# A change to a kernel

A Trainium2 kernel in Tile for eight cores. Each change is traced through the code before it is run; then its result is given, and at the end why.

## The inputs

From the reference program:

~~~python
kernel_name = 'mk_adj_resnorm_d1_adj_r2_b3974e'
_drawn_inputs = setup_float32
def setup_float32(seed: int=0):
    np.random.seed(seed)
    _w = jnp.asarray
    def _rec_inputs():
        import jax
        import jax.numpy as jnp
        _gk = jax.random.key(0)
        x = -0.0002928 + 1 * jax.random.normal(jax.random.fold_in(_gk, 1), (2048, 512), jnp.float32)
        _w = (1.0 + jnp.arange(2048, dtype=jnp.float32)) ** (-0.5)
        _w = _w / _w.mean()
        _pij = jnp.clip(0.00195312 * _w[:, None] * _w[None, :], 0.0, 1.0)
        _a = jax.random.uniform(jax.random.fold_in(_gk, 2), (2048, 2048)) < _pij
        _af = _a.astype(jnp.float32)
        adj = _af
        return (x, adj)
    x, adj = _rec_inputs()
    def _L0_gnn_setup():
        import jax, jax.numpy as jnp
        import numpy as np
        N = 2048
        D_IN = 512
        H = 16
        DH = D_IN // H
        ALPHA = 0.2
        MASK_VAL = -65500.0
        key = jax.random.key(0)
        ks = jax.random.split(key, 7)
        x = jax.random.normal(ks[0], (N, D_IN), dtype=jnp.float32)
        adj = jax.random.randint(ks[1], (N, N), 0, 2).astype(jnp.float32)
        s = 1.0 / np.sqrt(D_IN)
        W_seq = jax.random.normal(ks[2], (D_IN, D_IN), dtype=jnp.float32) * s
        a1 = jax.random.normal(ks[3], (DH,), dtype=jnp.float32) / np.sqrt(DH)
        a2 = jax.random.normal(ks[4], (DH,), dtype=jnp.float32) / np.sqrt(DH)
        W_out = jax.random.normal(ks[5], (D_IN, D_IN), dtype=jnp.float32) * s
        b_out = jax.random.normal(ks[6], (D_IN,), dtype=jnp.float32) * 0.01
        return {'x': x, 'adj': adj, 'W_seq': W_seq, 'a1': a1, 'a2': a2, 'W_out': W_out, 'b_out': b_out}
    _L0_gnn_all = _L0_gnn_setup()
    _L0_gnn_in = {k: v for k, v in _L0_gnn_all.items() if k in ('W_seq', 'a1', 'a2', 'W_out', 'b_out')}
    del _L0_gnn_all
    return {'x': x, 'adj': adj, 'L0_gnn_W_seq': _L0_gnn_in['W_seq'], 'L0_gnn_a1': _L0_gnn_in['a1'], 'L0_gnn_a2': _L0_gnn_in['a2'], 'L0_gnn_W_out': _L0_gnn_in['W_out'], 'L0_gnn_b_out': _L0_gnn_in['b_out']}
def setup_float32(seed=0):
    import zlib
    import numpy as np
    out = dict(_drawn_inputs(seed))
    spreads = {}
    factors = {'L0_gnn_b_out': 7.183}
    for name, (base, spread) in spreads.items():
        noise = np.random.default_rng([zlib.crc32(name.encode()), seed]).standard_normal(out[name].shape)
        drawn = base * np.exp(spread * noise) if base else spread * noise
        out[name] = jnp.asarray(drawn.astype(out[name].dtype))
    for name, factor in factors.items():
        out[name] = (out[name] * factor).astype(out[name].dtype)
    return out
def setup_inputs():
    return {k: jnp.asarray(v).astype(jnp.bfloat16) for k, v in setup_float32(0).items()}
~~~

## The kernel

This version passes the check below.

~~~python
import concourse.bass as bass
import concourse.tile as tile
from concourse import mybir
from concourse.libnrt import PhysicalAddress, get_dma_mask_from_physical, logical_to_physical_core_id
from concourse.masks import make_identity
A = mybir.AluOpType
ACT = mybir.ActivationFunctionType
AX = mybir.AxisListType
ET = mybir.EngineType
BF = mybir.dt.bfloat16
F32 = mybir.dt.float32
G8 = [list(range(8))]
NJ = 16
NI = 16
W33 = 33
W67 = 67
BANKS = ((0, 6), (6, 11), (11, 16))
NACT = (0, 0, 1, 1, 1, 1, 1, 1, 1, 2, 1, 2, 1, 2, 2, 1)
HALF = 5
def bank(it):
    b = 0 if it < 6 else 1 if it < 11 else 2
    return b, it - BANKS[b][0]
def input_shard_spec():
    return {"L0_gnn_W_seq": (None, ("core_a", "core_b", "hbm"))}
def kernel(tc, ins, outs):
    nc = tc.nc
    x, adj = ins["x"], ins["adj"]
    out = outs[0]
    with (
        tc.sbuf_pool(name="const", bufs=1) as cp,
        tc.sbuf_pool(name="keep", bufs=1) as kp,
    ):
        w = cp.tile([128, 4, 64], BF, name="w")
        nc.scalar.dma_start(out=w[:], in_=ins["L0_gnn_W_seq"].rearrange("(k p) c -> p k c", p=128))
        a12 = cp.tile([128, 2, 32], BF, name="a12")
        nc.scalar.dma_start(out=a12[:, 0, :], in_=ins["L0_gnn_a1"][:].partition_broadcast(128))
        nc.scalar.dma_start(out=a12[:, 1, :], in_=ins["L0_gnn_a2"][:].partition_broadcast(128))
        nc.scalar.preload_act_table_set("natural_log_exp_and_others")
        wo = kp.tile([128, 4, 512], BF, name="wo")
        bo = cp.tile([1, 512], BF, name="bo")
        xn = kp.tile([128, 2, 512], BF, name="xn")
        hid = kp.tile([128, NI, 64], BF, name="hid")
        hall = kp.tile([128, 2, 8, 64], BF, name="hall")
        ones = cp.tile([128, 256], BF, name="ones")
        nc.vector.memset(ones[:], 1.0)
        ident = cp.tile([128, 128], BF, name="ident")
        make_identity(nc, ident[:])
        eps = cp.tile([128, 1], F32, name="eps")
        nc.gpsimd.memset(eps[:], 1e-5)
        with (
            tc.sbuf_pool(name="big", bufs=1) as bp,
            tc.sbuf_pool(name="mm", bufs=6) as mpool,
            tc.sbuf_pool(name="pm", bufs=3) as ppool,
            tc.psum_pool(name="work", bufs=2) as wk,
        ):
            xT = bp.tile([128, 4, 2048], BF, name="xT")
            aT = bp.tile([128, NJ, 2048], BF, name="aT")
            ih_ = [slice(0, 1024), slice(1024, 2048)]
            for k in range(0, 4, 2):
                nc.sync.dma_start_transpose(xT[:, k:k + 2, ih_[0]], x[ih_[0], k * 128:(k + 2) * 128])
            nc.sync.dma_start_transpose(aT[:, 0:2, ih_[0]], adj[ih_[0], 0:256])
            for k in range(0, 4, 2):
                nc.sync.dma_start_transpose(xT[:, k:k + 2, ih_[1]], x[ih_[1], k * 128:(k + 2) * 128])
            nc.sync.dma_start_transpose(aT[:, 0:2, ih_[1]], adj[ih_[1], 0:256])
            for c in range(2, NJ, 2):
                nc.sync.dma_start_transpose(aT[:, c:c + 2, :], adj[:, c * 128:(c + 2) * 128])
            nc.sync.dma_start(out=wo[:], in_=ins["L0_gnn_W_out"].rearrange("(k p) c -> p k c", p=128))
            nc.sync.dma_start(out=bo[:], in_=ins["L0_gnn_b_out"][None, :])
            pid = nc.sync.partition_id()
            nc.sync.dma_start(out=xn[:], in_=x[bass.ds(pid * 256, 256), :].rearrange("(g p) f -> p g f", p=128))
            wa = cp.tile([128, 4, 4], BF, name="wa")
            prod = cp.tile([128, 2, 8, 32], F32, name="prod")
            waf = cp.tile([128, 2, 8], F32, name="waf")
            wv = w[:].rearrange("p k (h d) -> p (k h) d", d=32)
            for s in range(2):
                eng = nc.vector if s == 0 else nc.gpsimd
                eng.tensor_tensor(
                    out=prod[:, s], in0=wv, in1=a12[:, s, None, :].to_broadcast([128, 8, 32]), op=A.mult)
            for s in range(2):
                nc.vector.tensor_reduce(out=waf[:, s], in_=prod[:, s], axis=AX.X, op=A.add)
                nc.vector.tensor_copy(
                    out=wa[:, :, s * 2:(s + 1) * 2], in_=waf[:, s].rearrange("p (k h) -> p k h", h=2))
            R = bp.tile([128, 2, 2, 1024], BF, name="R")
            G = [cp.tile([128, 8, 2], F32, name=f"G{i}") for i in range(2)]
            nG = [cp.tile([128, 8, 2], F32, name=f"nG{i}") for i in range(2)]
            Fx = [cp.tile([128, 8, 2], F32, name=f"F{i}") for i in range(2)]
            VF = [bp.tile([128, 4, 2, W33], BF, name=f"VF{i}") for i in range(4)]
            VE = [bp.tile([128, 4, W67], BF, name=f"VE{i}") for i in range(4)]
            for q in range(4):
                nc.gpsimd.memset(VE[q][:, :, 0], 1.0)
            smax = cp.tile([128, 2], F32, name="smax")
            cu = cp.tile([128, 2 * W33], BF, name="cu")
            em = cp.tile([128, NI], F32, name="em")
            Us = bp.tile([128, NI, 2 * W33], BF, name="Us")
            rec = cp.tile([128, NI, 2], F32, name="rec")
            Ms, Ps = {}, {}
            def keyside_mm(ps, i, ks):
                for k in ks:
                    for c in range(8):
                        nc.tensor.matmul(ps[:, c, :], xT[:, k, (i * 8 + c) * 128:(i * 8 + c + 1) * 128], wa[:, k, :],
                                         start=(k == 0 and c == 0), stop=(k == 3), skip_group_check=True)
            def keyside_act(ps, i):
                nc.scalar.activation(out=G[i][:], in_=ps[:, :, 2:4], func=ACT.Exp, scale=0.8)
                nc.scalar.activation(out=Fx[i][:], in_=ps[:, :, 2:4], func=ACT.Exp, scale=0.2)
                nc.gpsimd.tensor_scalar(out=nG[i][:], in0=G[i][:], scalar1=-1.0, scalar2=None, op0=A.mult)
            def keyside_max(ps, i):
                nc.vector.tensor_reduce(out=smax[:, i:i + 1], in_=ps[:], axis=AX.XY, op=A.max,
                                        apply_absolute_value=True)
            def values_mm(pv, q):
                for c in range(4):
                    for k in range(4):
                        nc.tensor.matmul(pv[:, c].rearrange("p h d -> p (h d)"),
                                         xT[:, k, (q * 4 + c) * 128:(q * 4 + c + 1) * 128], w[:, k, :],
                                         start=(k == 0), stop=(k == 3))
            def values_dve(pv, q):
                fs = Fx[q // 2][:, (q % 2) * 4:(q % 2) * 4 + 4, :]
                nc.vector.tensor_tensor(out=VF[q][:, :, :, 0:32], in0=pv[:],
                                        in1=fs[:, :, :, None].to_broadcast([128, 4, 2, 32]), op=A.mult)
            def values_pool(q):
                sl = slice((q % 2) * 4, (q % 2) * 4 + 4)
                nc.gpsimd.tensor_copy(out=VF[q][:, :, :, 32], in_=Fx[q // 2][:, sl, :])
                nc.gpsimd.tensor_tensor(out=VE[q][:, :, 1:].rearrange("p c (h w) -> p c h w", w=W33), in0=VF[q][:],
                                        in1=G[q // 2][:, sl, :, None].to_broadcast([128, 4, 2, W33]), op=A.mult)
            def new_m(c):
                if c not in Ms:
                    Ms[c] = mpool.tile([128, 2, 2, 1024], BF, name="M")
                return Ms[c]
            def new_p(c):
                if c not in Ps:
                    Ps[c] = ppool.tile([128, 2, 2, 1024], BF, name="P")
                return Ps[c]
            def max_op(c, h, halves):
                M = new_m(c)
                o = M[:, :, h, :] if len(halves) == 2 else M[:, halves[0], h, :]
                r = R[:, :, h, :] if len(halves) == 2 else R[:, halves[0], h, :]
                if h < NACT[c]:
                    nc.scalar.activation(out=o, in_=r, func=ACT.Relu, bias=nG[c // 8][:, c % 8, h:h + 1], scale=1.0)
                else:
                    nc.vector.tensor_scalar(out=o, in0=r, scalar1=G[c // 8][:, c % 8, h:h + 1], scalar2=None, op0=A.max)
            def max_act(c, halves=(0, 1)):
                for h in range(NACT[c]):
                    max_op(c, h, halves)
            def max_dve(c, halves=(0, 1)):
                for h in (1, 0):
                    if h >= NACT[c]:
                        max_op(c, h, halves)
            def mask(eng, c, ih, hs):
                a, b = hs[0], hs[-1] + 1
                if b - a == 1:
                    eng.tensor_tensor(out=new_p(c)[:, ih, a, :], in0=Ms[c][:, ih, a, :], in1=aT[:, c, ih_[ih]], op=A.mult)
                else:
                    eng.tensor_tensor(out=new_p(c)[:, ih, a:b], in0=Ms[c][:, ih, a:b],
                                      in1=aT[:, c, None, ih_[ih]].to_broadcast([128, 2, 1024]), op=A.mult)
            RQ = [(1, 0), (1, 1), (0, 0), (0, 1)]
            def r_mm(rps, ih, n, ks):
                h, f = RQ[n]
                o = ih * 1024 + f * 512
                for k in ks:
                    nc.tensor.matmul(rps[n][:], wa[:, k, h:h + 1].to_broadcast([128, 128]), xT[:, k, o:o + 512],
                                     start=(k == 0), stop=(k == 3))
            def r_exp(rps, ih, n):
                h, f = RQ[n]
                nc.scalar.activation(out=R[:, ih, h, f * 512:(f + 1) * 512], in_=rps[n][:], func=ACT.Exp, scale=-0.8)
            with tc.manual_schedule(engines={ET.PE, ET.DVE, ET.Activation, ET.Pool}):
                with tc.psum_pool(name="pro", bufs=6) as pro:
                    dm = pro.tile([128, 512], F32, name="pp")
                    for _ in range(18):
                        nc.tensor.matmul(dm[:, 0:256], ones[:, 0:128], ones[:], start=True, stop=True)
                    rps = [pro.tile([128, 512], F32, name="pp") for _ in range(4)]
                    kps = wk.tile([128, 8, 4], F32, name="wkps")
                    for ks in ((0, 1), (2, 3)):
                        r_mm(rps, 0, 0, ks)
                        r_mm(rps, 0, 1, ks)
                        keyside_mm(kps, 0, ks)
                    for n in (2, 3):
                        r_mm(rps, 0, n, range(4))
                    r_exp(rps, 0, 0)
                    r_exp(rps, 0, 1)
                    keyside_act(kps, 0)
                    r_exp(rps, 0, 2)
                    r_exp(rps, 0, 3)
                    pv = wk.tile([128, 4, 2, 32], F32, name="wkps")
                    values_mm(pv, 0)
                    max_op(0, 1, (0,))
                    mask(nc.gpsimd, 0, 0, (1,))
                    keyside_max(kps, 0)
                    for c in range(1, HALF):
                        max_op(c, 1, (0,))
                    mask(nc.gpsimd, 1, 0, (1,))
                    max_op(0, 0, (0,))
                    max_op(1, 0, (0,))
                    mask(nc.vector, 0, 0, (0,))
                    values_dve(pv, 0)
                    values_pool(0)
                    mask(nc.vector, 1, 0, (0,))
                    for c in range(2, HALF):
                        max_act(c, (0,))
                    rps = [pro.tile([128, 512], F32, name="pp") for _ in range(4)]
                    kps1 = wk.tile([128, 8, 4], F32, name="wkps")
                    for n in range(4):
                        r_mm(rps, 1, n, (0, 1))
                    keyside_mm(kps1, 1, (0, 1))
                    for n in range(4):
                        r_mm(rps, 1, n, (2, 3))
                    keyside_mm(kps1, 1, (2, 3))
                    for n in range(4):
                        r_exp(rps, 1, n)
                    keyside_act(kps1, 1)
                with tc.psum_pool(name="acc", bufs=1, reuse_waits="tile") as accp:
                    Uacc = [accp.tile([128, n - m, 2, W33], F32, name=f"U{i}") for i, (m, n) in enumerate(BANKS)]
                    Aacc = [accp.tile([128, n - m, W67], F32, name=f"A{i}") for i, (m, n) in enumerate(BANKS)]
                    Ah = [a[:, :, 1:].rearrange("p i (h w) -> p i h w", w=W33) for a in Aacc]
                    def adj_ve(c):
                        n = 1 + NACT[c] * W33
                        rhs = VE[c // 4][:, c % 4, 0:n] if n > 1 else ones[:, 0:1]
                        for it in range(NI):
                            b, o = bank(it)
                            nc.tensor.matmul(Aacc[b][:, o, 0:n], aT[:, c, it * 128:(it + 1) * 128],
                                             rhs, start=(c == 0 and o == 0), stop=False, skip_group_check=True)
                    def acc_mm(acc, src, c, its, first):
                        for it in its:
                            b, o = bank(it)
                            for h in range(2):
                                nc.tensor.matmul(acc[b][:, o, h, :],
                                                 src[c][:, it // 8, h, (it % 8) * 128:(it % 8 + 1) * 128],
                                                 VF[c // 4][:, c % 4, h, :], start=(first and o == 0 and h == 0),
                                                 stop=False, skip_group_check=True)
                    def u_mm(c):
                        acc_mm(Uacc, Ms, c, range(NI), c == 0)
                    def a_mm(c):
                        acc_mm(Ah, Ps, c, range(NI), False)
                    for c in range(NJ):
                        last = c == NJ - 1
                        if c < 10:
                            adj_ve(c)
                        elif c < 13:
                            adj_ve(2 * c - 10)
                            adj_ve(2 * c - 9)
                        if c == 0:
                            for e in range(HALF):
                                max_op(e, 1, (1,))
                            for e in range(2):
                                max_op(e, 0, (1,))
                            for e in range(2, HALF):
                                max_act(e, (1,))
                            keyside_max(kps1, 1)
                        for e in (c + 1,) if c < 11 else (12, 13) if c == 11 else (14, 15) if c == 12 else ():
                            if e >= HALF:
                                max_act(e)
                                max_dve(e)
                        if c < NJ - 1:
                            mask(nc.gpsimd, c, 1, (1,))
                        if c >= 2:
                            mask(nc.vector, c, 0, (0, 1))
                        if c == 12:
                            for b, (m, n) in enumerate(BANKS):
                                nc.vector.tensor_scalar(out=em[:, m:n], in0=Aacc[b][:, :, 0], scalar1=0.0,
                                                        scalar2=None, op0=A.is_equal)
                        mask(nc.vector, c, 1, (0,) if c < NJ - 1 else (0, 1))
                        if c in (1, 4, 6):
                            q = (1, 4, 6).index(c) + 1
                            pv = wk.tile([128, 4, 2, 32], F32, name="wkps")
                            values_mm(pv, q)
                            values_dve(pv, q)
                            values_pool(q)
                        if c < 13:
                            u_mm(c)
                        elif c == 13:
                            u_mm(13)
                            u_mm(14)
                        if c >= 1:
                            a_mm(c - 1)
                        if c == 13:
                            u_mm(15)
                        if c == 9:
                            cps = wk.tile([128, 2 * W33], F32, name="wkps")
                            order = [j for j in sorted(range(NJ), key=lambda j: -NACT[j]) if NACT[j]]
                            for j in order:
                                n = NACT[j] * W33
                                nc.tensor.matmul(cps[:, 0:n], ones[:, 0:128], VE[j // 4][:, j % 4, 1:1 + n],
                                                 start=(j == order[0]), stop=(j == order[-1]), skip_group_check=True)
                        if c == 10:
                            nc.gpsimd.memset(hall[:, 0, 0, 0:1], 0.0)
                        if c == 11:
                            nc.vector.tensor_scalar(out=cu[:], in0=cps[:], scalar1=1.0 / 64, scalar2=None, op0=A.mult)
                            nc.vector.scalar_tensor_tensor(out=cu[64:128], in0=cps[64:128], scalar=1.0 / 64,
                                                           in1=cu[64:128], op0=A.mult, op1=A.subtract)
                        if c == 12:
                            for it in range(NI):
                                b, o = bank(it)
                                nc.tensor.matmul(Uacc[b][:, o].rearrange("p h d -> p (h d)"), ones[:, 0:128], cu[:],
                                                 start=False, stop=False, skip_group_check=True)
                    for it in range(NI):
                        b, o = bank(it)
                        nc.scalar.activation(out=Us[:, it, :], in_=Uacc[b][:, o].rearrange("p h w -> p (h w)"),
                                             func=ACT.Copy, scale=em[:, it:it + 1])
                    for it in range(NI):
                        b, o = bank(it)
                        nc.tensor.matmul(Aacc[b][:, o, 1:], ident[:], Us[:, it, :],
                                         start=False, stop=False, skip_group_check=True)
                    acc_mm(Ah, Ps, NJ - 1, range(NI), False)
                    for b, (m, n) in enumerate(BANKS):
                        nc.vector.reciprocal(out=rec[:, m:n], in_=Ah[b][:, :, :, 32])
                        nc.vector.tensor_tensor(out=hid[:, m:n].rearrange("p i (h d) -> p i h d", d=32),
                                                in0=Ah[b][:, :, :, 0:32],
                                                in1=rec[:, m:n, :, None].to_broadcast([128, n - m, 2, 32]), op=A.mult)
        with (
            tc.sbuf_pool(name="tail", bufs=1, reuse_waits="tile") as bp,
            tc.psum_pool(name="fin", bufs=1, reuse_waits="tile") as dp_,
        ):
            yo = [bp.tile([128, 512], BF, name=f"yo{g}") for g in range(2)]
            po = [[dp_.tile([128, 256], F32, name=f"po{g}{f}") for f in range(2)] for g in range(2)]
            cs = [slice(0, 256), slice(256, 512)]
            for g in range(2):
                for f in range(2):
                    nc.tensor.matmul(po[g][f][:], ones[0:1, 0:128], bo[:, cs[f]], start=True, stop=False)
            dm2 = dp_.tile([128, 256], F32, name="dm2")
            for _ in range(18):
                nc.tensor.matmul(dm2[:], ones[:, 0:128], ones[:], start=True, stop=True)
            with tc.collective(replica_groups=G8, shared_outs=[hall[:]], sems=1) as cc:
                inc = cc.remote_dma_broadcast_einops(hall[:], hid[:], remote_sem=cc.sems[0],
                                                     rearrange="R p (S g) f -> S p g R f", sizes={"g": 2})
                cc.wait_inc(cc.sems[0], 16, acquire=[hall[:]])
            pt = [dp_.tile([128, 4, 128], BF, name=f"pt{g}") for g in range(2)]
            hT = [bp.tile([128, 4, 128], BF, name=f"hT{g}") for g in range(2)]
            t = [bp.tile([128, 512], F32, name=f"t{g}") for g in range(2)]
            y = [bp.tile([128, 512], F32, name=f"y{g}") for g in range(2)]
            st = [bp.tile([128, 2, 6], F32, name=f"st{g}") for g in range(2)]
            mv = [bp.tile([128, 2], F32, name=f"mv{g}") for g in range(2)]
            rs = [bp.tile([128, 1], F32, name=f"rs{g}") for g in range(2)]
            def expo(g, f):
                nc.scalar.activation(out=t[g][:, cs[f]], in_=po[g][f][:], func=ACT.Exp)
            def relu_x(g, f):
                nc.vector.scalar_tensor_tensor(out=y[g][:, cs[f]], in0=po[g][f][:], scalar=0.0, in1=xn[:, g, cs[f]],
                                               op0=A.max, op1=A.add)
            def elu(g, f):
                nc.vector.scalar_tensor_tensor(out=y[g][:, cs[f]], in0=t[g][:, cs[f]], scalar=1.0, in1=y[g][:, cs[f]],
                                               op0=A.min, op1=A.add)
            def stats(g, f):
                nc.vector.bn_stats(out=st[g][:, f, :], in_=y[g][:, cs[f]])
            def aggr(g):
                nc.vector.bn_aggr(out=mv[g][:], in_=st[g][:])
            def rstd(g):
                nc.scalar.activation(out=rs[g][:], in_=mv[g][:, 1:2], func=ACT.Ln, bias=eps[:], scale=1.0)
                nc.scalar.activation(out=rs[g][:], in_=rs[g][:], func=ACT.Exp, scale=-0.5)
            def norm(g):
                nc.vector.tensor_scalar(out=yo[g][:], in0=y[g][:], scalar1=mv[g][:, 0:1], scalar2=rs[g][:],
                                        op0=A.subtract, op1=A.mult)
            with tc.manual_schedule(engines={ET.DVE, ET.Activation, ET.PE}):
                for g in range(2):
                    for k in range(4):
                        nc.tensor.transpose(pt[g][:, k, :], hall[:, g, 2 * k:2 * k + 2, :].rearrange("p r f -> p (r f)"), ident[:])
                nc.vector.tensor_copy(out=hT[0][:], in_=pt[0][:])
                nc.scalar.copy(out=hT[1][:], in_=pt[1][:])
                for g in range(2):
                    for f in range(2):
                        for k in range(4):
                            nc.tensor.matmul(po[g][f][:], hT[g][:, k, :], wo[:, k, cs[f]], start=False,
                                             stop=(k == 3))
                for g in range(2):
                    for f in range(2):
                        expo(g, f)
                def block(g, last):
                    relu_x(g, 0)
                    relu_x(g, 1)
                    if last:
                        norm(0)
                    elu(g, 0)
                    elu(g, 1)
                    stats(g, 0)
                    stats(g, 1)
                    aggr(g)
                    rstd(g)
                block(0, False)
                block(1, True)
                norm(1)
            ev = [bp.tile([128, 8, 512], BF, name=f"ev{g}") for g in range(2)]
            ov = out.rearrange("(r g p) f -> g p r f", g=2, r=8)
            parts = [(0, slice(0, 64)), (0, slice(64, 128)), (1, slice(0, 64)), (1, slice(64, 128))]
            with tc.collective(replica_groups=G8, shared_outs=[ev[0][:], ev[1][:]], sems=4) as cc:
                for arm in tc.SwitchCoreId([ET.Pool, ET.SP], n=128):
                    rank = arm.logical % 8
                    if rank:
                        dp = logical_to_physical_core_id(arm.logical - rank, 0)
                        dst = PhysicalAddress.from_phys(dp)
                        mask = get_dma_mask_from_physical(int(arm) % 128, dp)
                        for n, (g, ps) in enumerate(parts):
                            cc.remote_dma(ev[g][ps, rank, :], yo[g][ps, :], remote_sem=cc.sems[n], pid=dst.pnc,
                                          routing_id=dst.rid, dma_engine_mask=mask)
                    else:
                        cc.wait_entry_barrier(synchronizes=[ev[0][:], ev[1][:]])
                        tot = sum(
                            bin(get_dma_mask_from_physical(
                                logical_to_physical_core_id(arm.logical + r, 0), int(arm) % 128)).count("1")
                            for r in range(1, 8))
                        for n, (g, ps) in enumerate(parts):
                            if n % 2 == 0:
                                nc.sync.dma_start(out=ov[g][:, 0, :], in_=yo[g][:])
                            cc.wait_inc(cc.sems[n], tot, acquire=[ev[g][ps]])
                            nc.sync.dma_start(out=ov[g][ps, 1:8, :], in_=ev[g][ps, 1:8, :])
~~~

## The check

Each version is built for the chip and then run in the instruction-level simulator with its race detector on. The run must end, and the outputs must be finite and agree with the reference within bounds. A version can fail by a data race, a semaphore race, a deadlock, NaN or inf, wrong values, a read of memory that it has not written, or a refusal by the build. The simulator fills memory that was never written with NaN and refuses most reads of bytes that still belong to an earlier tile. Tile gives a tile its slot at its first write; tiles of one tag take their slots in the order in which the code first writes them, while other ready work may be reordered; a deadlock over slots is found when the kernel is built.

## Change 1, to the kernel above

~~~diff
--- before.py
+++ after.py
@@ -50,7 +50,7 @@
         with (
             tc.sbuf_pool(name="big", bufs=1) as bp,
             tc.sbuf_pool(name="mm", bufs=6) as mpool,
-            tc.sbuf_pool(name="pm", bufs=3) as ppool,
+            tc.sbuf_pool(name="pm", bufs=4) as ppool,
             tc.psum_pool(name="work", bufs=2) as wk,
         ):
             xT = bp.tile([128, 4, 2048], BF, name="xT")
@@ -225,10 +225,11 @@
                                                  src[c][:, it // 8, h, (it % 8) * 128:(it % 8 + 1) * 128],
                                                  VF[c // 4][:, c % 4, h, :], start=(first and o == 0 and h == 0),
                                                  stop=False, skip_group_check=True)
-                    def u_mm(c):
-                        acc_mm(Uacc, Ms, c, range(NI), c == 0)
-                    def a_mm(c):
-                        acc_mm(Ah, Ps, c, range(NI), False)
+                    half = [range(NI // 2), range(NI // 2, NI)]
+                    def u_mm(c, its=range(NI)):
+                        acc_mm(Uacc, Ms, c, its, c == 0)
+                    def a_mm(c, its=range(NI)):
+                        acc_mm(Ah, Ps, c, its, False)
                     for c in range(NJ):
                         last = c == NJ - 1
                         if c < 10:
@@ -236,6 +237,11 @@
                         elif c < 13:
                             adj_ve(2 * c - 10)
                             adj_ve(2 * c - 9)
+                        if c == 0:
+                            for e in range(4):
+                                u_mm(e, half[0])
+                            for e in range(2):
+                                a_mm(e, half[0])
                         if c == 0:
                             for e in range(HALF):
                                 max_op(e, 1, (1,))
@@ -263,13 +269,15 @@
                             values_mm(pv, q)
                             values_dve(pv, q)
                             values_pool(q)
-                        if c < 13:
+                        if c < 4:
+                            u_mm(c, half[1])
+                        elif c < 13:
                             u_mm(c)
                         elif c == 13:
                             u_mm(13)
                             u_mm(14)
                         if c >= 1:
-                            a_mm(c - 1)
+                            a_mm(c - 1, half[1] if c <= 2 else range(NI))
                         if c == 13:
                             u_mm(15)
                         if c == 9:
~~~

### Trace

1. The hunks in order.
 - `pm` goes from `bufs=3` to `bufs=4`: tag `P`, SBUF, one more [128, 2, 2, 1024] bf16 slot.
 - `half` is a new list of two ranges; `u_mm` and `a_mm` take `its`.
 - A block at `c == 0`, after `adj_ve(0)`: `u_mm(e, half[0])` for e = 0..3 and `a_mm(e, half[0])` for e = 0, 1. It reads Ms 0..3, Ps 0..1 and VF[0], and writes Uacc and Aacc.
 - `u_mm` for c < 4 covers only `half[1]`.
 - `a_mm(c - 1)` covers only `half[1]` for c = 1, 2.

2. Does the extra `P` slot overflow SBUF? One slot is 2·2·1024·2 = 8192 bytes per partition.
 - `const` is about 5.3 KB: prod 2048, bo 1024, w 512, ones 512, ident 256, and small tiles.
 - `keep` is 4096 + 3·2048 = 10240.
 - `big` is 16384 (xT) + 65536 (aT) + 8192 (R) + 2112 (VF) + 2144 (VE) + 2112 (Us) = 96480.
 - `mm` is 6·8192 = 49152; `pm` is now 32768.
 - The sum is near 194,000 bytes. The Trainium skill's page on SBUF gives about 208 KiB usable, 212,992 bytes. About 18 KB remain, far more than tile padding can take. `tail` opens after `big`, `mm` and `pm` close, so it adds nothing to this peak.

3. Is every (c, it) pair accumulated exactly once into Uacc?
 - c = 0: `half[0]` in the new block, then `if c < 4: u_mm(c, half[1])`. Its are 0..7 and 8..15.
 - c = 1..3: `half[0]` early in trip 0, `half[1]` at their own trip.
 - c = 4: `elif c < 13: u_mm(c)`, all sixteen. Trip 13 issues 13, 14 and 15 as before.
 Each pair occurs once.

4. The same for Aacc. Trip 1 gives `a_mm(0, half[1])`, trip 2 gives `a_mm(1, half[1])`, trip 3 gives `a_mm(2, range(NI))`, trip 15 gives `a_mm(14)`, and the tail calls `acc_mm(Ah, Ps, NJ - 1, ...)`. With the early halves of 0 and 1, each pair occurs once.

5. Do the start flags still land first in each Uacc bank? `start=(first and o == 0 and h == 0)` holds for c = 0 at it = 0, 6 and 11.
 - `u_mm(0, half[0])` runs it 0..7: start at it 0 (bank 0) and it 6 (bank 1). Its 0..5 fill bank 0; 6 and 7 fill o = 0 and 1 of bank 1.
 - `u_mm(1..3, half[0])` then adds to those same columns without start.
 - `u_mm(0, half[1])` runs it 8, 9, 10 at bank 1, o = 2, 3, 4, without start. Those columns have not been written since the start at it 6.
 - It 11 then starts bank 2, before any other write there.
 The danger would be a second start in bank 1, erasing the bits of its 6 and 7 after four trips of sums. There is none: it = 6 is not in `half[1]`. The Trainium skill's page on PSUM says that a matmul without the first flag overwrites where the bit is clear and adds where it is set. Thus o = 2..4 are overwritten by c = 0 and then added to by c = 1, 2, 3.

6. And in Aacc? `adj_ve(0)` precedes the block and starts at it = 0, 6, 11, all three banks. With NACT[0] = 0 its n is 1, so only column 0 of each slot gets its bit set. `a_mm(0, half[0])` finds columns 1..66 clear and overwrites; `a_mm(1, half[0])` adds. `a_mm(0, half[1])` in trip 1 comes after `adj_ve(1)`, also n = 1, so its columns are clear and overwritten. `adj_ve(2)`, n = 34, comes in trip 2 and adds VE to columns that trips 0 and 1 filled. No start follows the first three, so nothing is erased.

7. Are the early M reads written? Lhs is `src[c][:, it // 8, h, ...]`, index 0 for its 0..7, so half 0 of both heads is needed for c = 0..3.
 - Head 1: `max_op(0, 1, (0,))` and the loop `for c in range(1, HALF): max_op(c, 1, (0,))`.
 - Head 0, c = 0, 1: `max_op(0, 0, (0,))`, `max_op(1, 0, (0,))`.
 - Head 0, c = 2, 3: `max_act(c, (0,))`, whose range(NACT[c]) is range(1), so h = 0 on ScalarE.
 All are in the prologue. Each writes `M[:, 0, h, :]`, all 1024 columns.

8. Are the early P reads written? `mask(nc.gpsimd, 0, 0, (1,))` and `mask(nc.gpsimd, 1, 0, (1,))` write head 1, half 0; `mask(nc.vector, 0, 0, (0,))` and `mask(nc.vector, 1, 0, (0,))` write head 0. P of 2 and 3 has no such line before its own trip, and the block calls `a_mm` only for e = 0 and 1. That limit is what keeps it sound.

9. And VF? c // 4 = 0 for c = 0..3. `values_dve(pv, 0)` writes columns 0..31 and `values_pool(0)` column 32, both in the prologue. VF[1] is first needed at c = 4, whose `u_mm(4)` follows `values_dve(pv, 1)` of trip 1. Closed.

10. Does a cycle arise between in-order queues? The block's inputs all come from earlier lines. Uacc[0] and Uacc[1] take their PSUM space from `pro` tiles whose last readers are `r_exp(rps, 1, n)` on ScalarE; those need only earlier matmuls. After the block, VectorE and ScalarE write half 1 of M0..M4; if tile tracking makes that wait for the block's half-0 reads, the block waits for nothing behind those writes. PSUM space is six `acc` banks plus two `work` banks, eight in all, unchanged.

11. Slots over time. M6 at trip 5 needs M0 free: its last reader is `u_mm(0, half[1])` in trip 0, or the masks of trip 0. P4 at trip 4 needs P0 free: last reader `a_mm(0, half[1])` in trip 1. Both releases lie well before the request, and the extra slot only loosens P.

12. Ordering with other engines. The new matmuls write Uacc and Aacc; readers of these begin at c == 12 (`em`) and after the loop, and Tile orders them from the tracked accesses. Semaphores are not written by hand in this part. The operands are bf16 SBUF slices of 128 columns by 33, in one bank each, as legal as before. `half` is a fresh name, distinct from `HALF`, and is defined before use.

13. Weighing. The riskiest access is the split start in Uacc bank 1, where its 6..7 and 8..10 are first written in different calls; it closes on `start=(first and o == 0 and h == 0)`, true once per bank. Next is the early P read, closed by the four prologue masks. The sums change only in order, in fp32. The forecast is a pass.

Verdict before the run: it passes the check (chance of passing: 94 in 100).

### Result

The version passed the check.

## Why change 1 passed

A near version read memory that it had not written, or went out of bounds:

~~~text
concourse.bass_interp.WorkerFailure: Worker process crashed during simulation: 1 (exit code 1), 2 (exit code 1), 3 (exit code 1), 4 (exit code 1), 5 (exit code 1), 6 (exit code 1), 7 (exit code 1), 8 (exit code 1)
Worker 1 raised RuntimeError: Attempt to read data for sbuf tensor VF1_169 (id: 29) accessed memory that's uninitialized
(The other workers' errors are in this exception's `raised`, and on stderr.)
~~~

From that version to this one:

~~~diff
--- before.py
+++ after.py
@@ -239,5 +239,5 @@
                             adj_ve(2 * c - 9)
                         if c == 0:
-                            for e in range(HALF):
+                            for e in range(4):
                                 u_mm(e, half[0])
                             for e in range(2):
@@ -270,5 +270,5 @@
                             values_dve(pv, q)
                             values_pool(q)
-                        if c < HALF:
+                        if c < 4:
                             u_mm(c, half[1])
                         elif c < 13:
~~~

The easiest place to break is the set of chunks whose sums are pulled ahead in trip 0. The moved matmuls read two operands: `src[c]` and `VF[c // 4][:, c % 4, h, :]`. With `for e in range(4)`, e // 4 is 0, so only `VF[0]` is read, and `values_dve(pv, 0)` and `values_pool(0)` write it in the prologue.

The near version ran `for e in range(HALF)` with `HALF = 5`. Its e = 4 reads `VF[1]`. That tile is written only by `values_dve(pv, q)` and `values_pool(q)` with q = 1, in trip 1, while the block is issued in trip 0. The message names the tensor `VF1_169` as uninitialized, which is that read. M of chunk 4 was written in time, in half 0, so VF was the missing operand.

The second loop, `for e in range(2): a_mm(e, half[0])`, holds because the four prologue `mask` lines write half 0 of P for chunks 0 and 1 only. The accumulation flags hold because `start=(first and o == 0 and h == 0)` fires at it = 0, 6 and 11. The rule that decides is the message's, for a plain matmul: its SBUF operands need an earlier write.

The trace in hindsight. The forecast was right. Step 9 decided it: VF index 0 for chunks 0 to 3, and `VF[1]` first needed at c = 4 after trip 1; the near version's message confirms that boundary. Step 12 holds tensor by tensor: the `em` line at c == 12 reads Aacc only, and Uacc is first read by the `Us` activations after the loop. Step 5 is false in "after four trips of sums": the `half[0]` sums of chunks 0 to 3 are all issued in trip 0, so they are four chunks of sums; its argument on the start flags stands. The other counts recheck: `start` at it = 0, 6, 11; eight PSUM banks; each (c, it) pair once. The pass settles the doubts of steps 10 and 11 for the build and simulator only; on a chip they are not run.

To carry over. When matmuls over several chunks are moved ahead of a loop, check every operand of the last chunk moved, including tiles indexed by a quotient such as `c // 4`, against the trip that first writes them.
